# Node-update contraction with a pre-transposed update weight, and the final layer-1 feature sum moved from VectorE adds to TensorE accumulation in PSUM

A Trainium2 kernel in raw Bass, reviewed for correctness before it was run.

## The reference

~~~python
import numpy as np
import jax
import jax.numpy as jnp
def _softmax(x, axis=-1):
    return jax.nn.softmax(x, axis=axis)
def _gelu(x):
    return jax.nn.gelu(x, approximate=True)
def _silu(x):
    return jax.nn.silu(x)
def _sigmoid(x):
    return jax.nn.sigmoid(x)
def _layernorm(x, axis=-1, eps=1e-05):
    m = jnp.mean(x, axis=axis, keepdims=True)
    v = jnp.var(x, axis=axis, keepdims=True)
    return (x - m) / jnp.sqrt(v + eps)
def _scatter_add(tgt, idx, src, axis=0):
    return tgt.at[idx].add(src)
def _segment_sum(src, seg, n):
    return jax.ops.segment_sum(src, seg, n)
kernel_name = 'mk_gnn_resnorm_d2_gnn_r16_c14c93'
def setup_inputs(seed: int=0):
    np.random.seed(seed)
    _w = jnp.asarray
    def _rec_inputs():
        import jax
        import jax.numpy as jnp
        _gk = jax.random.key(seed)
        x = -0.0009044 + 1 * jax.random.normal(jax.random.fold_in(_gk, 1), (6250, 16), jnp.float32)
        src = jax.random.randint(jax.random.fold_in(_gk, 2), (200000,), 0, 6250, jnp.int32)
        dst = jnp.minimum((6250 * jax.random.uniform(jax.random.fold_in(_gk, 3), (200000,)) ** 2.0).astype(jnp.int32), 99999)
        _o = jnp.argsort(dst, stable=True)
        src = src[_o]
        dst = dst[_o]
        edge_attr_16 = -3.57403e-05 + 0.999761 * jax.random.normal(jax.random.fold_in(_gk, 12), (200000, 16), jnp.float32)
        edge_attr_8 = -5.3897e-05 + 0.999841 * jax.random.normal(jax.random.fold_in(_gk, 13), (200000, 8), jnp.float32)
        node_vec1 = -0.00472126 + 0.997171 * jax.random.normal(jax.random.fold_in(_gk, 15), (6250, 1), jnp.float32)
        return (x, src, dst, edge_attr_16, edge_attr_8, node_vec1)
    x, src, dst, edge_attr_16, edge_attr_8, node_vec1 = _rec_inputs()
    def _L0_gnn_setup():
        import jax, jax.numpy as jnp
        import numpy as np
        N_NODES = 6250
        N_EDGES = 200000
        D_NODE = 16
        D_EDGE = 8
        D_HIDDEN = 16
        key = jax.random.key(seed)
        ks = jax.random.split(key, 8)
        node_features = jax.random.normal(ks[0], (N_NODES, D_NODE), dtype=jnp.float32)
        edge_attr_e3nn = jax.random.normal(ks[1], (N_EDGES, D_EDGE), dtype=jnp.float32)
        node_attr_scalar_raw = jax.random.normal(ks[2], (N_NODES, 1), dtype=jnp.float32)
        W_msg_tp = jax.random.normal(ks[3], (D_NODE, D_EDGE, D_HIDDEN), dtype=jnp.float32)
        W_msg_lin = jax.random.normal(ks[4], (D_HIDDEN, D_HIDDEN), dtype=jnp.float32)
        W_upd_tp = jax.random.normal(ks[5], (D_NODE, D_HIDDEN, D_HIDDEN), dtype=jnp.float32)
        W_upd_lin = jax.random.normal(ks[6], (D_HIDDEN, D_NODE), dtype=jnp.float32)
        edge_index = jax.random.randint(ks[7], (2, N_EDGES), 0, N_NODES, dtype=jnp.int64)
        return {'node_features': node_features, 'edge_attr_e3nn': edge_attr_e3nn, 'node_attr_scalar_raw': node_attr_scalar_raw, 'W_msg_tp': W_msg_tp, 'W_msg_lin': W_msg_lin, 'W_upd_tp': W_upd_tp, 'W_upd_lin': W_upd_lin, 'edge_index': edge_index}
    _L0_gnn_all = _L0_gnn_setup()
    _L0_gnn_in = {k: v for k, v in _L0_gnn_all.items() if k in ('W_msg_tp', 'W_msg_lin', 'W_upd_tp', 'W_upd_lin')}
    del _L0_gnn_all
    def _L1_gnn_setup():
        import jax, jax.numpy as jnp
        import numpy as np
        N_NODES = 1875
        N_EDGES = 18750
        IN_FEATS = 16
        OUT_FEATS = 16
        EDGE_DIM = 16
        key = jax.random.key(seed)
        ks = jax.random.split(key, 8)
        feat = jax.random.normal(ks[0], (N_NODES, IN_FEATS), dtype=jnp.float32)
        efeat = jax.random.normal(ks[1], (N_EDGES, EDGE_DIM), dtype=jnp.float32)
        W_msg = jax.random.normal(ks[2], (EDGE_DIM, IN_FEATS * OUT_FEATS), dtype=jnp.float32) * 0.1
        b_msg = jnp.zeros((IN_FEATS * OUT_FEATS,), dtype=jnp.float32)
        W_attn = jax.random.normal(ks[3], (EDGE_DIM, IN_FEATS * OUT_FEATS), dtype=jnp.float32) * 0.1
        b_attn = jnp.zeros((IN_FEATS * OUT_FEATS,), dtype=jnp.float32)
        src = jax.random.randint(ks[4], (N_EDGES,), 0, N_NODES, dtype=jnp.int32)
        dst = jax.random.randint(ks[5], (N_EDGES,), 0, N_NODES, dtype=jnp.int32)
        return {'feat': feat, 'efeat': efeat, 'W_msg': W_msg, 'b_msg': b_msg, 'W_attn': W_attn, 'b_attn': b_attn, 'src': src, 'dst': dst}
    _L1_gnn_all = _L1_gnn_setup()
    _L1_gnn_in = {k: v for k, v in _L1_gnn_all.items() if k in ('W_msg', 'b_msg', 'W_attn', 'b_attn')}
    del _L1_gnn_all
    return {'x': x, 'src': src, 'dst': dst, 'edge_attr_16': edge_attr_16, 'edge_attr_8': edge_attr_8, 'node_vec1': node_vec1, 'L0_gnn_W_msg_tp': _L0_gnn_in['W_msg_tp'], 'L0_gnn_W_msg_lin': _L0_gnn_in['W_msg_lin'], 'L0_gnn_W_upd_tp': _L0_gnn_in['W_upd_tp'], 'L0_gnn_W_upd_lin': _L0_gnn_in['W_upd_lin'], 'L1_gnn_W_msg': _L1_gnn_in['W_msg'], 'L1_gnn_b_msg': _L1_gnn_in['b_msg'], 'L1_gnn_W_attn': _L1_gnn_in['W_attn'], 'L1_gnn_b_attn': _L1_gnn_in['b_attn']}
def reference(x, src, dst, edge_attr_16, edge_attr_8, node_vec1, L0_gnn_W_msg_tp, L0_gnn_W_msg_lin, L0_gnn_W_upd_tp, L0_gnn_W_upd_lin, L1_gnn_W_msg, L1_gnn_b_msg, L1_gnn_W_attn, L1_gnn_b_attn):
    import jax
    import jax.numpy as jnp
    def _L0_gnn_ref(node_features, edge_attr_e3nn, node_attr_scalar_raw, W_msg_tp, W_msg_lin, W_upd_tp, W_upd_lin, edge_index):
        import jax, jax.numpy as jnp
        import numpy as np
        N_NODES = 6250
        N_EDGES = 200000
        D_NODE = 16
        D_EDGE = 8
        D_HIDDEN = 16
        n_nodes = node_features.shape[0]
        row = edge_index[0]
        col = edge_index[1]
        norm_msg_tp = 1.0 / np.float32(np.sqrt(D_NODE * D_EDGE))
        norm_upd_tp = 1.0 / np.float32(np.sqrt(D_NODE * D_HIDDEN))
        norm_lin = 1.0 / np.float32(np.sqrt(D_HIDDEN))
        x_j = node_features[col]
        m = jnp.einsum('ei,ej,ijh->eh', x_j, edge_attr_e3nn, W_msg_tp) * norm_msg_tp
        m = jax.nn.silu(m)
        m = m @ W_msg_lin * norm_lin
        agg = jax.ops.segment_sum(m, row, num_segments=n_nodes)
        u = jnp.einsum('ni,nh,ihk->nk', node_features, agg, W_upd_tp) * norm_upd_tp
        u = jax.nn.silu(u)
        u = u @ W_upd_lin * norm_lin
        return node_features + u
    def _L1_gnn_ref(feat, efeat, W_msg, b_msg, W_attn, b_attn, src, dst):
        import jax, jax.numpy as jnp
        import numpy as np
        N_NODES = 1875
        N_EDGES = 18750
        IN_FEATS = 16
        OUT_FEATS = 16
        EDGE_DIM = 16
        N, in_f = feat.shape
        E = efeat.shape[0]
        w_m = (efeat @ W_msg + b_msg).reshape(E, in_f, -1)
        w_a = (efeat @ W_attn + b_attn).reshape(E, in_f, -1)
        h_src = feat[src][:, :, None]
        e1 = w_m * h_src
        e2 = w_a * h_src
        seg_max = jax.ops.segment_max(e2, dst, num_segments=N)
        ex = jnp.exp(e2 - seg_max[dst])
        denom = jax.ops.segment_sum(ex, dst, num_segments=N)
        attn = ex / denom[dst]
        ft = jax.ops.segment_sum(e1 * attn, dst, num_segments=N)
        return ft.sum(axis=1)
    edge_index = jnp.stack([src, dst])
    x = _layernorm(x + _L0_gnn_ref(x, edge_attr_8, node_vec1, L0_gnn_W_msg_tp, L0_gnn_W_msg_lin, L0_gnn_W_upd_tp, L0_gnn_W_upd_lin, edge_index), axis=-1)
    x = _layernorm(x + _L1_gnn_ref(x, edge_attr_16, L1_gnn_W_msg, L1_gnn_b_msg, L1_gnn_W_attn, L1_gnn_b_attn, src, dst), axis=-1)
    return x
_drawn_inputs = setup_inputs
def setup_inputs(seed=0):
    import zlib
    import numpy as np
    out = dict(_drawn_inputs(seed))
    spreads = {'L1_gnn_b_msg': (0.0, 0.1), 'L1_gnn_b_attn': (0.0, 0.1)}
    factors = {}
    for name, (base, spread) in spreads.items():
        noise = np.random.default_rng([zlib.crc32(name.encode()), seed]).standard_normal(out[name].shape)
        drawn = base * np.exp(spread * noise) if base else spread * noise
        out[name] = jnp.asarray(drawn.astype(out[name].dtype))
    for name, factor in factors.items():
        out[name] = (out[name] * factor).astype(out[name].dtype)
    return out
~~~

## The kernel before

This version passed the check below.

Parts that the change does not touch are left out, as marked.

~~~python
from contextlib import ExitStack
import concourse.bass as bass
from concourse import mybir
F32 = mybir.dt.float32
F16 = mybir.dt.float16
BF16 = mybir.dt.bfloat16
I32 = mybir.dt.int32
ALU = mybir.AluOpType
ACT = mybir.ActivationFunctionType
AX = mybir.AxisListType.X
N = 6250
E = 200000
D = 16
DE = 8
P = 125
CH = E // P
J = 8
LANES = 128
B4 = 4
ROW8, ROW16 = 1000, 2000
WORDS = 3
LO = 8
HI = -(-N // LO)
NB = -(-HI // 128)
NG = NB * LO
NPAD = NB * 128 * LO
HIP = NB * 128
C = D * D
BIG = 1.0e38
SMP = 4
SBL = CH // SMP
PL = 128
TN = -(-N // PL)
RN = 10
NEAR = 3
GP = 128
G4 = 4
NTB = 5
NT = 214
GT = 2 * NT
U = 8
MW = 15
KS = 99
EW = 51
HI3, MID2, LOW1, ONE1 = 0, 3 * D, 5 * D, 6 * D
EMPTY, NEUTRAL = GP * GT, GP * GT + 1
ROWS = GP * GT + 2
SKIP = ROWS
assert GP * GT * G4 >= E + (G4 - 1) * N and J == 2 * G4
EPS = 1e-5
FULL = N // (128 * LO)
REST = (N - FULL * 128 * LO) // LO
LAST = N - FULL * 128 * LO - REST * LO
CUT = 512
SAMPLE_STEP = 3
SEARCHES = (TN + 1) // RN
assert SEARCHES * RN == TN + 1 and PL * TN >= N
KNOWN_STEP = [SAMPLE_STEP + 1 + (n + 1) * (RN + 2) for n in range(SEARCHES)]
BLOCK_STEP = KNOWN_STEP[-1]
TOTAL_STEP = BLOCK_STEP + TN + 1 + 7
PAY_STEP = TOTAL_STEP + 6
FILL_STEP = PAY_STEP + 5
OVER_STEP = FILL_STEP + 2
KEY_STEP = OVER_STEP + 1 + 4 + 4 + 1 + 2 + 2
GROUP_STEPS = KEY_STEP + 6
def gnn(nc, x, src, dst, ea16, ea8, node_vec1, Wmt, Wml, Wut, Wul, Wm, bm, Wa, ba, out):
    ctx = ExitStack()
    with ctx:
        def sb(name, shape, dt=F32):
            return ctx.enter_context(nc.sbuf_tensor(name, shape, dt))
        def sem(name):
            return ctx.enter_context(nc.semaphore(name))
        btab = nc.dram_tensor("btab", (NPAD, DE * D), F32, kind="Internal").ap()
        x1tab = nc.dram_tensor("x1tab", (NPAD, D), F32, kind="Internal").ap()
        smax = nc.dram_tensor("smax", (ROWS, C), F32, kind="Internal").ap()
        ssum = nc.dram_tensor("ssum", (ROWS, 2 * C), F32, kind="Internal").ap()
        lasttab = nc.dram_tensor("lasttab", (NPAD,), I32, kind="Internal").ap()
        stab = nc.dram_tensor("stab", (G4 + E + G4, WORDS), I32, kind="Internal").ap()
        tab8 = nc.dram_tensor("tab8", (G4 + E + G4, DE), F32, kind="Internal").ap()
        tab16 = nc.dram_tensor("tab16", (G4 + E + G4, D), F32, kind="Internal").ap()
        etab = nc.dram_tensor("etab", (GP, NT, J * EW), I32, kind="Internal").ap()
        meta1 = nc.dram_tensor("meta1", (GP, NT, MW), I32, kind="Internal").ap()
        gtab = nc.dram_tensor("gtab", (GP * GT, 4), F32, kind="Internal").ap()
        ident = sb("ident", [128, 128])
        ones = sb("ones", [128, 128])
        iota_i = sb("iota_i", [128, HI + 16], I32)
        iota_hi = sb("iota_hi", [128, HI], F16)
        iota_lo = sb("iota_lo", [128, LO])
        iota_p = sb("iota_p", [128, 3])
        xa = sb("xa", [128, NB, LO, D])
        y = sb("y", [128, NB, LO, D])
        yc = sb("yc", [128, NB, LO, D])
        stat = sb("stat", [128, 3, NG])
        w0 = sb("w0", [128, DE * D])
        w0t = sb("w0t", [D, D * DE])
        wu = sb("wu", [128, C])
        wlin = sb("wlin", [128, 128])
        wul = sb("wul", [128, 128])
        w1 = sb("w1", [D + 1, D, 2, D])
        w1p = sb("w1p", [D + 1, 3, 2 * C], BF16)
        w1r = sb("w1r", [D + 1, 2 * C])
        w99 = sb("w99", [KS, 2 * C], BF16)
        identb = sb("identb", [128, 128], BF16)
        ends = sb("ends", [GP, 8])
        hrow = sb("hrow", [GP, 1], I32)
        lasti = sb("lasti", [128, NB, LO], I32)
        consts_made = sem("consts_made")
        inputs_in = sem("inputs_in")
        index_in = sem("index_in")
# ... lines 110 to 129 left out
        def gsb(name, shape, dt=F32):
            return groups.enter_context(nc.sbuf_tensor(name, shape, dt))
# ... lines 132 to 148 left out
        pg = groups.enter_context(nc.psum_tensor("pg", [128, 2, CUT], F32))
# ... lines 150 to 157 left out
        with ExitStack() as st:
            def tsb(name, shape, dt=F32):
                return st.enter_context(nc.sbuf_tensor(name, shape, dt))
# ... lines 161 to 192 left out
            pt = st.enter_context(nc.psum_tensor("pt", [128, 2, CUT], F32))
            pb = st.enter_context(nc.psum_tensor("pb", [128, 2, 2, CUT], F32))
            block = st.enter_context(nc.Block())
            @block.sync
            def _(sp):
                sp.dma_start(smpi[:, :], dst.rearrange("(p a e) -> p a e", p=P, a=SMP)[:, :, 0], allow_slow_non_contiguous=True).then_inc(sample_in, 16)
                sp.dma_start(srci[:, :], src.rearrange("(p e) -> p e", p=P)).then_inc(index_in, 16)
                sp.wait_ge(consts_made, 12)
# ... lines 201 to 209 left out
                sp.dma_start(w0[0:D, :], Wmt.rearrange("i j h -> i (j h)")).then_inc(inputs_in, 16)
                sp.dma_start(wu[0:D, :], Wut.rearrange("i h k -> i (h k)")).then_inc(inputs_in, 16)
                for l in range(LO):
                    s = slice(l * D, (l + 1) * D)
# ... lines 214 to 232 left out
                for h in range(2):
                    sp.wait_ge(btab_out[h], 16 * ((NB + 1 - h) // 2))
                sp.wait_ge(last_step, 7)
                sp.dma_start(lasttab[0:PL * TN].rearrange("(p t) -> p t", p=PL), lasto[:, :]).then_inc(last_out, 16)
# ... lines 237 to 283 left out
            def _(v):
# ... lines 285 to 368 left out
                v.wait_ge(w_step, 1)
                v.tensor_tensor(w1r[:, :], w1f, w1p[:, 0, :], ALU.subtract).then_inc(w_step, 1)
                v.wait_ge(w_step, 2)
                v.tensor_copy(w1p[:, 1, :], w1r[:, :]).then_inc(w_step, 1)
                v.wait_ge(w_step, 3)
                v.tensor_tensor(w1r[:, :], w1r[:, :], w1p[:, 1, :], ALU.subtract).then_inc(w_step, 1)
                v.wait_ge(w_step, 4)
                v.tensor_copy(w1p[:, 2, :], w1r[:, :]).then_inc(w_step, 1)
            @block.tensor
            def _(pe):
                pe.wait_ge(consts_made, 3)
                pe.wait_ge(g_step, SAMPLE_STEP)
                pe.matmul(pg[:, 0, 0:P * SMP], ones[0:P, :], smpd[:, :, :].rearrange("q p a -> q (p a)"),
                          start=True, stop=True).then_inc(g_pe, 1)
                pe.wait_ge(consts_made, 8)
                pe.wait_ge(inputs_in, 16 * (5 + 2 * LO + 4))
# ... lines 385 to 397 left out
                        ins = pe.matmul(pb[:, (s // 2) % 2, s % 2, r * 128:(r + 1) * 128], xt[:, 4 * s + r, :], w0t[:, :],
                                        start=True, stop=True)
                    ins.then_inc(b_made, 1)
                pe.wait_ge(g_step, TOTAL_STEP)
                pe.matmul(pg[:, 1, 0:1], tri[0:PL, :], ngf[:, 2, TN - 1:TN], start=True, stop=True).then_inc(g_pe, 1)
            @block.scalar
            def _(act):
                act.wait_ge(index_in, 16)
                act.copy(words[:, :, 2], srci[:, :]).then_inc(src_put, 1)
                act.wait_ge(inputs_in, 16 * (5 + 2 * LO + 4))
                act.copy(w0t[:, :].rearrange("i (h j) -> i h j", h=D),
                         w0[0:D, :].rearrange("i (j h) -> i h j", j=DE)).then_inc(w0_turned, 1)
                for s in range(NG // 4):
                    act.wait_ge(xt_made, s + 1)
                    act.copy(xt[0:D, 4 * s:4 * s + 4, :].rearrange("c g n -> c (g n)"), pt[0:D, s % 2, :]).then_inc(xt_copied, 1)
                for s in range(NG // 4):
                    act.wait_ge(b_made, s + 1)
                    if s >= 4:
                        act.wait_ge(btab_out[(s // 2) % 2], 16 * (s // 4))
                    act.copy(bst[:, (s // 2) % 2, (s % 2) * 4:(s % 2) * 4 + 4, :].rearrange("p l c -> p (l c)"),
                             pb[:, (s // 2) % 2, s % 2, :]).then_inc(b_copied, 1)
                act.wait_ge(near_in[(SEARCHES - 1) % NEAR], 16 * RN * ((SEARCHES - 1) // NEAR + 1))
                act.dma_start(tab8[G4:G4 + E, :].rearrange("(q e) c -> q (e c)", e=ROW8 // DE),
                              ea8.rearrange("(q e) c -> q (e c)", e=ROW8 // DE)).then_inc(tables_in, 16)
                act.dma_start(tab16[G4:G4 + E, :].rearrange("(q e) c -> q (e c)", e=ROW16 // D),
                              ea16.rearrange("(q e) c -> q (e c)", e=ROW16 // D)).then_inc(tables_in, 16)
        with ExitStack() as st:
            def tsb(name, shape, dt=F32):
                return st.enter_context(nc.sbuf_tensor(name, shape, dt))
# ... lines 427 to 447 left out
            pagg = st.enter_context(nc.psum_tensor("pagg", [128, 2, CUT], F32))
# ... lines 449 to 476 left out
            G = J // G4
# ... lines 478 to 558 left out
            def _(v):
# ... lines 560 to 641 left out
                def stationaries(k, c):
                    h = c % 2
                    v.wait_ge(used, k + 1)
                    v.wait_ge(act_done, 2 * k + 2)
                    v.tensor_tensor(res[:, h, :, :], sact[:, h, :, :], s1[:, h, :, :], ALU.subtract).then_inc(res_done, 1)
                    rest_of(k, c)
                    v.wait_ge(hi_done, k + 1)
                    for i in range(J):
# ... lines 650 to 654 left out
                        if i == 2:
                            v.wait_ge(s2_done, k + 1)
                            v.tensor_tensor(s3[:, h, :, :], res[:, h, :, :], s2[:, h, :, :], ALU.subtract).then_inc(s3_done, 1)
                            lowest_of(k, c)
                        if i == 1:
# ... lines 660 to 679 left out
                v.wait_ge(summed, 1)
                v.tensor_copy(aggt[:, 0:CUT], pagg[:, 0, :]).then_inc(agg_copied, 1)
                v.tensor_copy(aggt[:, CUT:HI], pagg[:, 1, 0:HI - CUT]).then_inc(agg_copied, 1)
            @block.scalar
            def _(act):
# ... lines 685 to 687 left out
                def middle(k, c):
                    act.wait_ge(rest_split, k + 1)
                    act.copy(split(c, MID2, LOW1).rearrange("p j (a c) -> p j a c", a=2),
                             rest[:, c % 2, :, :].unsqueeze(2).to_broadcast([LANES, J, 2, D])).then_inc(mid_split, 1)
                def one_tile(k, c, t):
                    h = c % 2
                    act.wait_ge(join_out[c], 16 * (t + 1))
                    act.wait_ge(words_in[c], 16 * (t + 1))
                    act.copy(joined[:, c, :, EW - 1], hl[:, c, :, 2]).then_inc(src_kept, 1)
                    act.wait_ge(features_in[c], 16 * (t + 1))
                    act.copy(split(c, HI3, MID2).rearrange("p j (a c) -> p j a c", a=3),
                             e16[:, c, :, :].unsqueeze(2).to_broadcast([LANES, J, 3, D])).then_inc(high_split, 1)
                    act.wait_ge(ohl_done, k + 1)
                    act.copy(ohx[:, h, :, :, :], ohl[:, h, :, :].unsqueeze(3).to_broadcast([LANES, J, LO, D])).then_inc(ohx_done, 1)
                    act.wait_ge(msg_done, k + 1)
                    act.activation(sact[:, h, :, :], msg[:, h, :, :], ACT.Silu, scale=float((D * DE) ** -0.5)).then_inc(act_done, 1)
# ... lines 704 to 711 left out
            def _(pe):
# ... lines 713 to 715 left out
                pe.wait_ge(g_step, FILL_STEP)
                pe.transpose(pg[0:4, 0, 0:128], prep[:, :], ident[:, :]).then_inc(g_pe, 1)
                pe.wait_ge(g_step, OVER_STEP)
                pe.transpose(pg[:, 1, 0:4], pre[:, 1, :], ident[0:4, 0:4]).then_inc(g_pe, 1)
                pe.wait_ge(g_step, KEY_STEP)
                pe.matmul(pg[:, 0, 0:1], shift[:, :], ends[:, 4:5], start=True, stop=True).then_inc(g_pe, 1)
                def one_tile(k, c, t):
                    h = c % 2
# ... lines 724 to 734 left out
                pe.matmul(pagg[:, 1, 0:HI - CUT], zb[:, 0:128], zb[:, 0:HI - CUT], start=False, stop=True,
                          skip_group_check=True).then_inc(summed, 1)
        groups.close()
        def layer_norm(v, step, base):
            a = lambda t: t[:, :, :, :].rearrange("p b l c -> p (b l) c")
            v.tensor_reduce(stat[:, 0, :], a(y), AX, ALU.add).then_inc(step, 1)
            v.wait_ge(step, base + 1)
            v.tensor_scalar(stat[:, 1, :], stat[:, 0, :], 1.0 / D, None, ALU.mult).then_inc(step, 1)
            v.wait_ge(step, base + 2)
            v.tensor_tensor(a(yc), a(y), stat[:, 1, :].unsqueeze(2).to_broadcast([128, NG, D]), ALU.subtract).then_inc(step, 1)
            v.wait_ge(step, base + 3)
            v.tensor_tensor(a(y), a(yc), a(yc), ALU.mult).then_inc(step, 1)
            v.wait_ge(step, base + 4)
            v.tensor_reduce(stat[:, 0, :], a(y), AX, ALU.add).then_inc(step, 1)
            v.wait_ge(step, base + 5)
            v.tensor_scalar(stat[:, 1, :], stat[:, 0, :], 1.0 / D, EPS, ALU.mult, ALU.add).then_inc(step, 1)
            return base + 6
        def layer_norm_end(v, step, base, root):
# ... lines 753 to 755 left out
            v.wait_ge(step, base + 1)
            v.tensor_tensor(a(y), a(yc), stat[:, 0, :].unsqueeze(2).to_broadcast([128, NG, D]), ALU.mult).then_inc(step, 1)
            return base + 2
        with ExitStack() as st:
            def tsb(name, shape, dt=F32):
                return st.enter_context(nc.sbuf_tensor(name, shape, dt))
# ... lines 762 to 766 left out
            pa = st.enter_context(nc.psum_tensor("pa", [128, 2, CUT], F32))
            pc = st.enter_context(nc.psum_tensor("pc", [128, 2, CUT], F32))
            pu = st.enter_context(nc.psum_tensor("pu", [128, 2, CUT], F32))
            pv = st.enter_context(nc.psum_tensor("pv", [128, 2, CUT], F32))
# ... lines 771 to 781 left out
            block = st.enter_context(nc.Block())
            def bank(t, b):
                return t[:, b // 4, (b % 4) * 128:(b % 4) * 128 + 128]
            @block.tensor
            def _(pe):
                for b in range(NB):
                    ins = pe.matmul(bank(pa, b), aggt[:, b * 128:(b + 1) * 128], wlin[:, :], start=True, stop=True)
                ins.then_inc(agg_made, 1)
                for s in range(NG // 2):
                    if s >= 2:
                        pe.wait_ge(prod_done, s - 1)
                    for r in range(2):
                        ins = pe.matmul(pc[:, s % 2, r * C:(r + 1) * C], xt[:, 2 * s + r, :], wu[0:D, :], start=True, stop=True)
                    ins.then_inc(c_made, 1)
                pe.wait_ge(us_done, 1)
                for b in range(NB):
                    ins = pe.transpose(bank(pu, b), us[:, b, :, :].rearrange("p l c -> p (l c)"), ident[:, :])
                ins.then_inc(ut_made, 1)
                pe.wait_ge(ut_copied, 1)
                for b in range(NB):
                    ins = pe.matmul(bank(pv, b), ut[:, b, :], wul[:, :], start=True, stop=True)
                ins.then_inc(v_made, 1)
            @block.vector
            def _(v):
                flat = lambda t: t[:, :, :, :].rearrange("p b l c -> p (b l c)")
                n = NB * 128
                psum_flat = lambda t: t[:, :, :].rearrange("p a c -> p (a c)")[:, 0:n]
                v.wait_ge(agg_made, 1)
                v.tensor_scalar(flat(agg), psum_flat(pa), D ** -0.5, None, ALU.mult).then_inc(agg_in, 1)
                v.wait_ge(agg_in, 1)
                ag = agg[:, :, :, :].rearrange("p b l c -> p (b l) c")
                uu = u[:, :, :, :].rearrange("p b l c -> p (b l) c")
                for s in range(NG // 2):
                    v.wait_ge(c_made, s + 1)
                    if s >= 2:
                        v.wait_ge(u_done, s - 1)
                    v.tensor_tensor(prod[:, s % 2, :, :, :], pc[:, s % 2, :].rearrange("p (r h k) -> p r h k", r=2, h=D),
                                    ag[:, 2 * s:2 * s + 2, :].unsqueeze(3).to_broadcast([128, 2, D, D]),
                                    ALU.mult).then_inc(prod_done, 1)
                    v.wait_ge(prod_done, s + 1)
                    v.tensor_reduce(uu[:, 2 * s:2 * s + 2, :], prod[:, s % 2, :, :, :].rearrange("p r h k -> p r k h"), AX,
                                    ALU.add).then_inc(u_done, 1)
                v.tensor_scalar(flat(yc), flat(xa), 2.0, None, ALU.mult).then_inc(n_step, 1)
                v.wait_ge(ut_made, 1)
                v.tensor_copy(ut[:, :, :].rearrange("p b c -> p (b c)"), psum_flat(pu)).then_inc(ut_copied, 1)
                v.wait_ge(v_made, 1)
                v.wait_ge(n_step, 1)
                v.scalar_tensor_tensor(out=flat(y), in0=psum_flat(pv), scalar=D ** -0.5, in1=flat(yc), op0=ALU.mult,
                                       op1=ALU.add).then_inc(n_step, 1)
                v.wait_ge(n_step, 2)
                base = layer_norm(v, n_step, 2)
                layer_norm_end(v, n_step, base, n_root)
            @block.scalar
            def _(act):
                act.wait_ge(u_done, NG // 2)
                act.activation(us[:, :, :, :], u[:, :, :, :], ACT.Silu, scale=float((D * D) ** -0.5)).then_inc(us_done, 1)
                act.wait_ge(n_step, 8)
                act.activation(stat[:, 2, :], stat[:, 1, :], ACT.Sqrt).then_inc(n_root, 1)
            @block.sync
            def _(sp):
                sp.wait_ge(n_step, 10)
                sp.dma_start(x1tab.rearrange("(b p l) c -> p b (l c)", p=128, l=LO),
                             y[:, :, :, :].rearrange("p b l c -> p b (l c)")).then_inc(x1_out, 16)
                sp.wait_ge(x1_out, 16)
        with ExitStack() as st:
            def tsb(name, shape, dt=F32):
                return st.enter_context(nc.sbuf_tensor(name, shape, dt))
# ... lines 849 to 857 left out
            pt = st.enter_context(nc.psum_tensor("pt1", [128, J, 128], BF16))
            gap = st.enter_context(nc.psum_tensor("gap", [128, C], F32))
            pw = st.enter_context(nc.psum_tensor("pw", [128, 4, CUT], F32))
            ps = st.enter_context(nc.psum_tensor("ps", [128, 2, CUT], F32))
# ... lines 862 to 885 left out
            H = J // 2
            MS = 5
            FIRST_NEG, SECOND_NEG, KEEP, MASKS, FORGET = 1, 2, 3, 4, 12
# ... lines 889 to 1008 left out
            def _(pe):
# ... lines 1010 to 1013 left out
                def body(t, q):
# ... lines 1015 to 1051 left out
                    if now:
                        n, b, r = now
                        pe.wait_ge(chain, MS * n + 5)
                        pe.matmul(gap[:, :], nident[:, :], state[:, b % 4, 0:C], start=False, stop=True).then_inc(gap_done, 1)
                    if done:
                        n, b, r = done
# ... lines 1058 to 1073 left out
            def _(v):
# ... lines 1075 to 1110 left out
                def most_of_first(at):
                    n, b, r = at
                    v.wait_ge(chain, MS * n + 4)
                    v.scalar_tensor_tensor(out=state[:, b % 4, 0:C], in0=state[:, b % 4, C:2 * C], scalar=word(b, SECOND_NEG),
                                           in1=top[:, 6, :], op0=ALU.add, op1=ALU.max).then_inc(chain, 1)
                def less_most(at, half):
                    n, b, r = at
                    v.wait_ge(chain, MS * n + (5 if half == 0 else 4))
                    s = work[:, b % 4, half * H:(half + 1) * H, :, 0, :]
                    v.tensor_tensor(s, s, channels(state[:, b % 4, half * C:(half + 1) * C]).unsqueeze(1).to_broadcast([GP, H, D, D]),
                                    ALU.subtract).then_inc(less, 1)
                def products(at, half):
                    n, b, r = at
                    v.wait_ge(exped, 2 * n + 2 - half)
                    w = work[:, b % 4, half * H:(half + 1) * H, :, :, :]
                    v.tensor_tensor(w[:, :, :, 1, :], w[:, :, :, 1, :], w[:, :, :, 0, :], ALU.mult).then_inc(p_done, 2)
# ... lines 1127 to 1162 left out
        with ExitStack() as st:
            def tsb(name, shape, dt=F32):
                return st.enter_context(nc.sbuf_tensor(name, shape, dt))
# ... lines 1166 to 1173 left out
            wgt = tsb("wgt", [128, 4, 2 * GP])
            run = tsb("run", [128, 4, 2 * GP])
            rowf = tsb("rowf", [GP, 4])
            nodex = tsb("nodex", [GP, 2], I32)
            nodeo = tsb("nodeo", [GP, 2], I32)
            xm = tsb("xm", [GP, 2, D])
            minv = tsb("minv", [GP, 2, D, D])
            mft = tsb("mft", [GP, 2, D])
            mstat = tsb("mstat", [GP, 3, 2])
            ym = tsb("ym", [GP, 2, D])
            ymc = tsb("ymc", [GP, 2, D])
            tab = tsb("tab", [128, NTB, LO * D, 2, D])
            ft = tsb("ft", [128, NB, LO, D])
            inv = tsb("inv", [128, 2, LO * D, D])
            least = tsb("least", [128, 1])
            pm = st.enter_context(nc.psum_tensor("pm", [128, 5, 4, 128], F32))
            tail_in = sem("merge_tail_in")
            head_in = sem("merge_head_in")
            xm_in = sem("merge_xm_in")
            nodes_made = sem("merge_nodes_made")
            least_made = sem("least_made")
            turned = sem("merge_turned")
            m_beside = sem("merge_m_beside")
            LAST_STEP = 22
            step = sem("merge_step")
            exped = sem("merge_exped")
            back = sem("merge_back")
            ht_made = sem("merge_ht_made")
            weighed = sem("merge_weighed")
            m_logged = sem("merged_logged")
            m_guessed = sem("merged_guessed")
            m_step = sem("merged_step")
            m_root = sem("merged_root")
            m_out = sem("merged_out")
            row_in = [sem(f"row_in{b}") for b in range(NTB)]
            logged = sem("logged")
            guessed = sem("guessed")
            f_step = sem("f_step")
            FS = 7
            n_step = sem("l1_norm_step")
            n_root = sem("l1_norm_root")
            block = st.enter_context(nc.Block())
            def part(s, a, f):
                c = slice(f * 128, (f + 1) * 128)
                return both[:, s, c] if a == 0 else ht[:, s, C:3 * C][:, c]
            msum = ht[:, :, C:3 * C].rearrange("p s (i a o) -> p s i a o", i=D, a=2)
            @block.sync
            def _(sp):
                sp.dma_start(ht[:, 1, 0:C], smax[0:GP * GT, :].rearrange("(p t) c -> p t c", t=GT)[:, GT - 1, :]).then_inc(tail_in, 16)
                sp.dma_start(ht[:, 1, C:3 * C], ssum[0:GP * GT, :].rearrange("(p t) c -> p t c", t=GT)[:, GT - 1, :]).then_inc(tail_in, 16)
                sp.wait_ge(n_step, 10)
                nfull = FULL * 128 * LO
                sp.dma_start(out[0:nfull, :].rearrange("(b p l) c -> p b (l c)", p=128, l=LO),
                             y[:, 0:FULL, :, :].rearrange("p b l c -> p b (l c)")).then_inc(out_out, 16)
                sp.dma_start(out[nfull:nfull + REST * LO, :].rearrange("(p l) c -> p (l c)", l=LO),
                             y[0:REST, FULL, :, :].rearrange("p l c -> p (l c)")).then_inc(out_out, 16)
                sp.dma_start(out[N - LAST:N, :].rearrange("(p l) c -> p (l c)", l=LAST),
                             y[REST:REST + 1, FULL, 0:LAST, :].rearrange("p l c -> p (l c)")).then_inc(out_out, 16)
                sp.wait_ge(out_out, 48)
            @block.gpsimd
            def _(g):
                at = bass.IndirectOffsetOnAxis(ap=hrow[:, 0:1], axis=0)
                g.indirect_dma_start(ht[:, 0, 0:C], None, smax, at).then_inc(head_in, 16)
                g.indirect_dma_start(ht[:, 0, C:3 * C], None, ssum, at).then_inc(head_in, 16)
                for b in range(NB):
                    if b >= NTB:
                        g.wait_ge(f_step, FS * (b - NTB + 1))
                    for l in range(LO):
                        g.indirect_dma_start(tab[:, b % NTB, l * D:(l + 1) * D, :, :].rearrange("p i a o -> p (i a o)"), None,
                                             ssum,
                                             bass.IndirectOffsetOnAxis(ap=lasti[:, b, l:l + 1], axis=0)).then_inc(row_in[b % NTB], 16)
                    if b == 0:
                        g.wait_ge(nodes_made, 2)
                        for s in range(2):
                            g.indirect_dma_start(xm[:, s, :], None, x1tab,
                                                 bass.IndirectOffsetOnAxis(ap=nodex[:, s:s + 1], axis=0)).then_inc(xm_in, 16)
                g.wait_ge(m_step, 12)
                g.wait_ge(out_out, 48)
                for s in range(2):
# ... lines 1253 to 1265 left out
                            n += 1
                pe.wait_ge(step, 2)
                for s in range(2):
                    ins = pe.matmul(pm[:, 4, s, :], ones[:, :], kd[:, s, :], start=True, stop=True)
                ins.then_inc(turned, 1)
                pe.wait_ge(step, LAST_STEP)
                n = 0
                for f in range(4):
                    for s in range(2):
                        ins = pe.transpose(pm[:, n // 4, n % 4, :], run[:, f, :].rearrange("c (p s) -> c p s", s=2)[:, :, s], ident[:, :])
                        n += 1
                ins.then_inc(back, 1)
            @block.vector
            def _(v):
                def sums_of_heads_and_tails():
                    for s in range(2):
                        v.tensor_scalar(kd[:, s, :], ident[0:GP, 0:GP], ends[:, s:s + 1], None, ALU.mult).then_inc(step, 1)
                    v.tensor_copy(nodex[:, :], ends[:, 0:2]).then_inc(nodes_made, 1)
                    v.tensor_tensor(rowf[:, 0:1], ends[:, 0:1], ends[:, 1:2], ALU.not_equal).then_inc(step, 1)
                    v.tensor_tensor(rowf[:, 1:2], ends[:, 1:2], ends[:, 2:3], ALU.not_equal).then_inc(step, 1)
                    v.tensor_scalar(rowf[:, 2:4], ends[:, 0:2], -float(N), None, ALU.add).then_inc(step, 1)
                    v.wait_ge(step, 5)
                    v.tensor_tensor(rowf[:, 0:2], rowf[:, 0:2], rowf[:, 2:4], ALU.mult).then_inc(step, 1)
                    v.wait_ge(step, 6)
                    v.tensor_scalar(nodeo[:, :], rowf[:, 0:2], float(N), None, ALU.add).then_inc(nodes_made, 1)
# ... lines 1291 to 1293 left out
                    for s in range(2):
                        v.tensor_copy(both[:, s, :].rearrange("p (i a o) -> p i a o", i=D, a=2),
                                      ht[:, s, 0:C].rearrange("p (i o) -> p i o", i=D).unsqueeze(2).to_broadcast([GP, D, 2, D])).then_inc(m_beside, 1)
                    v.wait_ge(turned, 1)
                    n = 0
# ... lines 1299 to 1317 left out
                    v.tensor_tensor(wgt[:, :, :], cs[:, 0, :, :, :].rearrange("c f p s -> c f (p s)"), top[:, :, :],
                                    ALU.subtract).then_inc(step, 1)
                    v.wait_ge(step, 20)
                    v.tensor_tensor(dec[:, :, 1:], dec[:, :, 1:], top[:, :, 1:], ALU.subtract).then_inc(step, 1)
                def seq(a, f):
                    return cs[:, a, f, :, :].rearrange("c p s -> c (p s)")
# ... lines 1324 to 1336 left out
                def merged_features():
# ... lines 1338 to 1345 left out
                    v.wait_ge(m_step, 3)
                    v.tensor_reduce(mft[:, :, :], t.rearrange("p s i o -> p s o i"), AX, ALU.add).then_inc(m_step, 1)
                    v.wait_ge(xm_in, 32)
                    v.wait_ge(m_step, 4)
                    v.tensor_tensor(ym[:, :, :], xm[:, :, :], mft[:, :, :], ALU.subtract).then_inc(m_step, 1)
                    v.wait_ge(m_step, 5)
                    v.tensor_reduce(mstat[:, 0, :], ym[:, :, :], AX, ALU.add).then_inc(m_step, 1)
                    v.wait_ge(m_step, 6)
                    v.tensor_scalar(mstat[:, 1, :], mstat[:, 0, :], 1.0 / D, None, ALU.mult).then_inc(m_step, 1)
                    v.wait_ge(m_step, 7)
                    v.tensor_tensor(ymc[:, :, :], ym[:, :, :], mstat[:, 1, :].unsqueeze(2).to_broadcast([GP, 2, D]), ALU.subtract).then_inc(m_step, 1)
                    v.wait_ge(m_step, 8)
                    v.tensor_tensor(ym[:, :, :], ymc[:, :, :], ymc[:, :, :], ALU.mult).then_inc(m_step, 1)
                    v.wait_ge(m_step, 9)
                    v.tensor_reduce(mstat[:, 0, :], ym[:, :, :], AX, ALU.add).then_inc(m_step, 1)
                    v.wait_ge(m_step, 10)
                    v.tensor_scalar(mstat[:, 1, :], mstat[:, 0, :], 1.0 / D, EPS, ALU.mult, ALU.add).then_inc(m_step, 1)
                def merged_end():
                    v.wait_ge(m_root, 1)
                    v.reciprocal(mstat[:, 0, :], mstat[:, 2, :]).then_inc(n_step, 1)
                    v.wait_ge(n_step, 1)
                    v.tensor_tensor(ym[:, :, :], ymc[:, :, :], mstat[:, 0, :].unsqueeze(2).to_broadcast([GP, 2, D]), ALU.mult).then_inc(m_step, 1)
                def features(b):
                    s, t = tab[:, b % NTB, :, 0, :], tab[:, b % NTB, :, 1, :]
                    v.wait_ge(row_in[b % NTB], 16 * LO * (b // NTB + 1))
                    v.wait_ge(guessed, b + 1)
                    halves = [slice(h * LO * D // 2, (h + 1) * LO * D // 2) for h in range(2)]
                    for x in (t, s):
                        for h in halves:
                            ins = v.tensor_tensor(x[:, h], x[:, h], inv[:, b % 2, h, :], ALU.mult)
                        ins.then_inc(f_step, 1)
                    v.wait_ge(f_step, FS * b + 2)
                    for h in halves:
                        ins = v.scalar_tensor_tensor(out=t[:, h], in0=s[:, h], scalar=-2.0, in1=t[:, h], op0=ALU.add, op1=ALU.mult)
                    ins.then_inc(f_step, 1)
                    t = t.rearrange("p (l i) o -> p l i o", i=D)
                    for n, half in enumerate((8, 4, 2)):
                        v.wait_ge(f_step, FS * b + 3 + n)
                        v.tensor_tensor(t[:, :, 0:half, :], t[:, :, 0:half, :], t[:, :, half:2 * half, :], ALU.add).then_inc(f_step, 1)
                    v.wait_ge(f_step, FS * b + 6)
                    v.tensor_tensor(ft[:, b, :, :], t[:, :, 0, :], t[:, :, 1, :], ALU.add).then_inc(f_step, 1)
                v.memset(least[:, :], 1.0e-30).then_inc(least_made, 1)
                sums_of_heads_and_tails()
                features(0)
                scan_of_sums()
                features(1)
                rows_back()
                features(2)
                features(3)
                merged_features()
                features(4)
                merged_end()
                for b in range(5, NB):
                    features(b)
                v.wait_ge(f_step, FS * NB)
                v.tensor_tensor(y[:, :, :, :], y[:, :, :, :], ft[:, :, :, :], ALU.subtract).then_inc(n_step, 1)
                v.wait_ge(n_step, 2)
                base = layer_norm(v, n_step, 2)
                layer_norm_end(v, n_step, base, n_root)
            @block.scalar
            def _(act):
                def guess(b):
                    act.wait_ge(row_in[b % NTB], 16 * LO * (b // NTB + 1))
                    if b >= 2:
                        act.wait_ge(f_step, FS * (b - 2) + 3)
                    act.activation(inv[:, b % 2, :, :], tab[:, b % NTB, :, 0, :], ACT.Ln, bias=least[:, :]).then_inc(logged, 1)
                    act.wait_ge(logged, b + 1)
                    act.activation(inv[:, b % 2, :, :], inv[:, b % 2, :, :], ACT.Exp, scale=-1.0).then_inc(guessed, 1)
# ... lines 1414 to 1427 left out
                for b in range(4, NB):
                    guess(b)
                act.wait_ge(n_step, 8)
                act.activation(stat[:, 2, :], stat[:, 1, :], ACT.Sqrt).then_inc(n_root, 1)
_INS = ['x', 'src', 'dst', 'edge_attr_16', 'edge_attr_8', 'node_vec1', 'L0_gnn_W_msg_tp', 'L0_gnn_W_msg_lin',
        'L0_gnn_W_upd_tp', 'L0_gnn_W_upd_lin', 'L1_gnn_W_msg', 'L1_gnn_b_msg', 'L1_gnn_W_attn', 'L1_gnn_b_attn']
_OUTS = [((N, D), 'float32')]
def kernel(**inputs):
# ... lines 1436 to 1441 left out
    for name in _INS:
        a = _np.ascontiguousarray(inputs[name])
        arrays[f"in_{name}_dram"] = a
        args.append(nc.dram_tensor(f"in_{name}_dram", a.shape, _mybir.dt.from_np(a.dtype), kind="ExternalInput").ap())
    for i, (shape, dtype) in enumerate(_OUTS):
        dt = _mybir.dt.from_np(_np.dtype(dtype))
        args.append(nc.dram_tensor(f"out_{i}_dram", shape, dt, kind="ExternalOutput").ap())
# ... lines 1449 to 1452 left out
~~~

## The change

The change lightens VectorE work in two places. ScalarE makes a transposed copy of the update weight once, so that the layer-0 node products come out of the matmul with the contracted index innermost and the reduction reads unit-stride data. In the last stage, the four-level tree of adds over the 16 input channels becomes 16 accumulating identity matmuls per node block on the otherwise idle TensorE. The result stays in PSUM until one subtraction folds it into `y`.

~~~diff
--- before.py
+++ after.py
@@ -93,8 +93,9 @@
         stat = sb("stat", [128, 3, NG])
         w0 = sb("w0", [128, DE * D])
         w0t = sb("w0t", [D, D * DE])
         wu = sb("wu", [128, C])
+        wut = sb("wut", [D, C])
         wlin = sb("wlin", [128, 128])
         wul = sb("wul", [128, 128])
         w1 = sb("w1", [D + 1, D, 2, D])
         w1p = sb("w1p", [D + 1, 3, 2 * C], BF16)
@@ -406,8 +407,9 @@
                 act.copy(words[:, :, 2], srci[:, :]).then_inc(src_put, 1)
                 act.wait_ge(inputs_in, 16 * (5 + 2 * LO + 4))
                 act.copy(w0t[:, :].rearrange("i (h j) -> i h j", h=D),
                          w0[0:D, :].rearrange("i (j h) -> i h j", j=DE)).then_inc(w0_turned, 1)
+                act.copy(wut[:, :].rearrange("i (k h) -> i k h", k=D), wu[0:D, :].rearrange("i (h k) -> i k h", k=D))
                 for s in range(NG // 4):
                     act.wait_ge(xt_made, s + 1)
                     act.copy(xt[0:D, 4 * s:4 * s + 4, :].rearrange("c g n -> c (g n)"), pt[0:D, s % 2, :]).then_inc(xt_copied, 1)
                 for s in range(NG // 4):
@@ -790,9 +792,9 @@
                 for s in range(NG // 2):
                     if s >= 2:
                         pe.wait_ge(prod_done, s - 1)
                     for r in range(2):
-                        ins = pe.matmul(pc[:, s % 2, r * C:(r + 1) * C], xt[:, 2 * s + r, :], wu[0:D, :], start=True, stop=True)
+                        ins = pe.matmul(pc[:, s % 2, r * C:(r + 1) * C], xt[:, 2 * s + r, :], wut[:, :], start=True, stop=True)
                     ins.then_inc(c_made, 1)
                 pe.wait_ge(us_done, 1)
                 for b in range(NB):
                     ins = pe.transpose(bank(pu, b), us[:, b, :, :].rearrange("p l c -> p (l c)"), ident[:, :])
@@ -814,13 +816,13 @@
                 for s in range(NG // 2):
                     v.wait_ge(c_made, s + 1)
                     if s >= 2:
                         v.wait_ge(u_done, s - 1)
-                    v.tensor_tensor(prod[:, s % 2, :, :, :], pc[:, s % 2, :].rearrange("p (r h k) -> p r h k", r=2, h=D),
-                                    ag[:, 2 * s:2 * s + 2, :].unsqueeze(3).to_broadcast([128, 2, D, D]),
+                    v.tensor_tensor(prod[:, s % 2, :, :, :], pc[:, s % 2, :].rearrange("p (r k h) -> p r k h", r=2, h=D),
+                                    ag[:, 2 * s:2 * s + 2, :].unsqueeze(2).to_broadcast([128, 2, D, D]),
                                     ALU.mult).then_inc(prod_done, 1)
                     v.wait_ge(prod_done, s + 1)
-                    v.tensor_reduce(uu[:, 2 * s:2 * s + 2, :], prod[:, s % 2, :, :, :].rearrange("p r h k -> p r k h"), AX,
+                    v.tensor_reduce(uu[:, 2 * s:2 * s + 2, :], prod[:, s % 2, :, :, :], AX,
                                     ALU.add).then_inc(u_done, 1)
                 v.tensor_scalar(flat(yc), flat(xa), 2.0, None, ALU.mult).then_inc(n_step, 1)
                 v.wait_ge(ut_made, 1)
                 v.tensor_copy(ut[:, :, :].rearrange("p b c -> p (b c)"), psum_flat(pu)).then_inc(ut_copied, 1)
@@ -1182,12 +1184,12 @@
             mstat = tsb("mstat", [GP, 3, 2])
             ym = tsb("ym", [GP, 2, D])
             ymc = tsb("ymc", [GP, 2, D])
             tab = tsb("tab", [128, NTB, LO * D, 2, D])
-            ft = tsb("ft", [128, NB, LO, D])
             inv = tsb("inv", [128, 2, LO * D, D])
             least = tsb("least", [128, 1])
             pm = st.enter_context(nc.psum_tensor("pm", [128, 5, 4, 128], F32))
+            pf = st.enter_context(nc.psum_tensor("pf", [128, 2, CUT], F32))
             tail_in = sem("merge_tail_in")
             head_in = sem("merge_head_in")
             xm_in = sem("merge_xm_in")
             nodes_made = sem("merge_nodes_made")
@@ -1208,9 +1210,10 @@
             row_in = [sem(f"row_in{b}") for b in range(NTB)]
             logged = sem("logged")
             guessed = sem("guessed")
             f_step = sem("f_step")
-            FS = 7
+            FS = 3
+            ft_summed = sem("ft_summed")
             n_step = sem("l1_norm_step")
             n_root = sem("l1_norm_root")
             block = st.enter_context(nc.Block())
             def part(s, a, f):
@@ -1236,9 +1239,9 @@
                 g.indirect_dma_start(ht[:, 0, 0:C], None, smax, at).then_inc(head_in, 16)
                 g.indirect_dma_start(ht[:, 0, C:3 * C], None, ssum, at).then_inc(head_in, 16)
                 for b in range(NB):
                     if b >= NTB:
-                        g.wait_ge(f_step, FS * (b - NTB + 1))
+                        g.wait_ge(ft_summed, b - NTB + 1)
                     for l in range(LO):
                         g.indirect_dma_start(tab[:, b % NTB, l * D:(l + 1) * D, :, :].rearrange("p i a o -> p (i a o)"), None,
                                              ssum,
                                              bass.IndirectOffsetOnAxis(ap=lasti[:, b, l:l + 1], axis=0)).then_inc(row_in[b % NTB], 16)
@@ -1274,8 +1277,15 @@
                     for s in range(2):
                         ins = pe.transpose(pm[:, n // 4, n % 4, :], run[:, f, :].rearrange("c (p s) -> c p s", s=2)[:, :, s], ident[:, :])
                         n += 1
                 ins.then_inc(back, 1)
+                for b in range(NB):
+                    pe.wait_ge(f_step, FS * (b + 1))
+                    t = tab[:, b % NTB, :, 1, :].rearrange("p (l i) o -> p l i o", i=D)
+                    for i in range(D):
+                        ins = pe.matmul(pf[:, b // 4, (b % 4) * 128:(b % 4 + 1) * 128], ident[:, :], t[:, :, i, :],
+                                        start=i == 0, stop=i == D - 1)
+                    ins.then_inc(ft_summed, 1)
             @block.vector
             def _(v):
                 def sums_of_heads_and_tails():
                     for s in range(2):
@@ -1377,14 +1387,8 @@
                     v.wait_ge(f_step, FS * b + 2)
                     for h in halves:
                         ins = v.scalar_tensor_tensor(out=t[:, h], in0=s[:, h], scalar=-2.0, in1=t[:, h], op0=ALU.add, op1=ALU.mult)
                     ins.then_inc(f_step, 1)
-                    t = t.rearrange("p (l i) o -> p l i o", i=D)
-                    for n, half in enumerate((8, 4, 2)):
-                        v.wait_ge(f_step, FS * b + 3 + n)
-                        v.tensor_tensor(t[:, :, 0:half, :], t[:, :, 0:half, :], t[:, :, half:2 * half, :], ALU.add).then_inc(f_step, 1)
-                    v.wait_ge(f_step, FS * b + 6)
-                    v.tensor_tensor(ft[:, b, :, :], t[:, :, 0, :], t[:, :, 1, :], ALU.add).then_inc(f_step, 1)
                 v.memset(least[:, :], 1.0e-30).then_inc(least_made, 1)
                 sums_of_heads_and_tails()
                 features(0)
                 scan_of_sums()
@@ -1396,10 +1400,11 @@
                 features(4)
                 merged_end()
                 for b in range(5, NB):
                     features(b)
-                v.wait_ge(f_step, FS * NB)
-                v.tensor_tensor(y[:, :, :, :], y[:, :, :, :], ft[:, :, :, :], ALU.subtract).then_inc(n_step, 1)
+                v.wait_ge(ft_summed, NB)
+                flat = y[:, :, :, :].rearrange("p b l c -> p (b l c)")
+                v.tensor_tensor(flat, flat, pf[:, :, :].rearrange("p a c -> p (a c)")[:, 0:NB * 128], ALU.subtract).then_inc(n_step, 1)
                 v.wait_ge(n_step, 2)
                 base = layer_norm(v, n_step, 2)
                 layer_norm_end(v, n_step, base, n_root)
             @block.scalar
~~~

## The check

The check is the build for the chip, then a run in the instruction-level simulator with its race detector on. The run must end, and the outputs must be finite and agree with the reference within bounds. The ways it can end:

A. it passes
B. a data race: two accesses to the same memory (SBUF, PSUM or DRAM) that nothing orders, a PSUM bank conflict among them
C. a semaphore race: a wait that different increments can meet, or an increment or clear that is not ordered with a wait and can change what the wait sees
D. deadlock or hang: instructions wait on each other for ever, whether the build finds the cycle, the simulator stops, or the run times out
E. NaN or inf turns up in an output or on the way
F. wrong values: finite, but they differ from the reference by more than the check allows
G. a read of memory that was never written or still holds another tile's data, or an access out of bounds
H. the build refuses the kernel: no space, an operand or instruction that the hardware rules do not allow, or a check of the builder such as low-precision accumulation
I. the chip stops the program with an error

## The review, before the run

**Weight copy `wut`.**
- ScalarE writes it after `act.wait_ge(inputs_in, 16 * (5 + 2 * LO + 4))`. The `wu` DMA is issued right after `w0` on the same semaphore, so the full count covers it.
- The copy carries no `then_inc`. ScalarE is FIFO, and every later `xt_copied` increment follows it. TensorE consumes `xt` in that block, and the reader is a matmul two Blocks later.
- `aggt` already crosses a Block boundary with no semaphore wait at its first matmul, so the boundary also orders engine work.

**Layout in layer 0.**
- `wut[i, k*16+h] = Wut[i, h, k]`, and both sides of the copy are [16, 16, 16].
- `pc` is then read as `p (r k h)`. `ag` is indexed (r, h), and `unsqueeze(2)` broadcasts it over k. The reduce over the last axis sums h and leaves (r, k), which matches `uu`.
- The `prod` double buffer still waits on `u_done`, `s - 1`.

**`f_step` counts.**
- `features(b)` now increments three times: t product, s product, fused step. `FS = 3` matches.
- The wait `FS * b + 2` covers both products.
- ScalarE's `FS * (b - 2) + 3` still means the third step of `features(b-2)`, after both reads of that `inv` half.
- TensorE waits `FS * (b + 1)`, so `t` is final for block b. The last value is 21, and VectorE makes 21 increments over NB = 7.
- Only VectorE increments `f_step` and only TensorE increments `ft_summed`.

**Reuse of `tab`.** Gather b ≥ 5 waits `ft_summed` ≥ b − 4, which is the last matmul on block b − 5. That matmul follows every VectorE step on the slot, and those follow ScalarE's `guessed`. No reader remains when the DMA overwrites the slot.

**Deadlock.**
- The new loop sits after `pe.wait_ge(step, LAST_STEP)` and the transposes, so the gather for block 5 now depends on the scan.
- Reaching step 22 takes the head and tail gathers, which are issued first, and ScalarE work. The visible ScalarE tail places guesses 4 and later last.
- `rows_back` needs `back`, which precedes the new loop. `features(5)` needs gather 5, then `ft_summed` ≥ 1, which needs `features(0)` and the scan, and VectorE runs both before `features(5)`. No cycle appears.

**PSUM.**
- `pm` takes 5 banks and `pf` 2, so 7 of 8 are used.
- Blocks 0–3 fill bank 0 of `pf` and 4–6 part of bank 1, in 128-column pieces.
- The Trainium skill's PSUM page says a starting matmul clears written-bits over its bank and quadrants but keeps the data. Groups run one after another, so finished columns survive. The old `bank(pa, b)` matmuls rely on the same behaviour.
- VectorE reads `pf` only after `ft_summed` reaches 7, so no bank is shared in time with TensorE writes.

**Index map.** Output column `l*16 + o` of piece b is flat offset `b*128 + l*16 + o`, the same as `y` flattened as `(b l c)`. The slice takes 896 of 1024 columns. The sign is unchanged: the fused step yields −t/s and `y` subtracts it.

**Numerics.**
- An identity matmul mixes partitions, so one inf or NaN in a padding row would poison a whole column, which the lane-wise adds did not do.
- A row with s = t = 0 gives an inverse near 1e30, products of 0 and a fused result of 0, so it stays finite. Real rows keep a sum of about one or more. Padding rows already had to gather valid rows.
- fp32 addition order changes only at rounding level.

**Space.** `wut` costs 1 KiB per partition throughout. The last stage drops the 3.5 KiB `ft`. The tile lists of the other stages are partly unseen. The change also takes one more semaphore.

**Least trusted place.** `pe.matmul(pf[...], ident[:, :], t[:, :, i, :], ...)` passes a moving operand of shape [128, 8, 16] (strides 512 and 1) against a flat [128, 128] output. The element counts agree and the pattern is legal for the engine. A builder that insists on equal shapes would refuse it. No visible matmul here uses that form.

Chances: A 0.87, B 0.02, C 0.01, D 0.01, E 0.02, F 0.02, G 0.01, H 0.03, I 0.01.
Forecast: A

## The result

The version passed the check. It also gave the right result on a Trainium2 chip.

## Which parts matter

Each of these was run through the same check:

- the change without its part at lines 410 to 794 (from `for s in range(NG // 4):`) of the kernel before: gave wrong values ("output 0 (6250, 16): relative error 1.120e+00 (under 2e-2 is asked for); farthest at (3318, 12): -2.208951473236084 for 2.5955088138580322")
- the change without its part at lines 1240 to 1278 (from `g.wait_ge(f_step, FS * (b - NTB + 1))`) of the kernel before: deadlocked ("DeadlockException: Deadlock detected! / simulate(): machine quiescent with 15 timeline(s) still parked — deadlock: /   core 0 I-7201: parked on SemWait { wait: SyncWait { sync_type: semaphore, id: 250, ant_name: Some("l1_norm_step"), wait_mode: sem_ge_imm, wait_value: Some(10), wait_reg: None }, receive_overhead_ns: 0 }")

## Why

The printed result decides the outcome: the check passed, with the race detector on, and the chip gave the right values.

**Layer 0 layout.** The copy makes `wut[i, k*16+h] = Wut[i, h, k]`. The matmul therefore leaves `pc` in the order that `rearrange("p (r k h) -> p r k h", r=2, h=D)` reads. `unsqueeze(2)` repeats `ag` over k, so the last axis of `prod` is h and the plain `tensor_reduce` sums the right index.

The first left-out run shows that the halves belong together. Its range covers the copy into `wut` and the matmul's change of operand, while the VectorE hunk below it stays. `pc` then holds (h k) but is read as (k h), which contracts a transposed weight. All shapes agree, so nothing is refused, and the run ended in "relative error 1.120e+00".

The copy has no increment of its own. It precedes the `xt_copied` copies on the same in-order engine, and its reader sits in a later `nc.Block()`. The race detector accepted this. Which of the two orders it credited is not shown.

**Counts in the last stage.** With NB = 7 and `FS = 3`, `features(b)` increments `f_step` three times: t product, s product and fused step.
- TensorE's `pe.wait_ge(f_step, FS * (b + 1))` asks for 3, 6, … 21, and 21 is the total.
- ScalarE's `FS * (b - 2) + 3` is still the third step of `features(b-2)`, now its last, after both products have read `inv`.
- Had `FS` stayed 7, `v.wait_ge(f_step, FS * b + 2)` at b = 1 would ask for 9 when at most 5 increments can exist. That is not run.

**Slot reuse.** TensorE is now the last reader of a `tab` slot, and `g.wait_ge(ft_summed, b - NTB + 1)` gates the gathers for b = 5 and 6 on it. The old `f_step` wait with `FS = 3` would pass once the fused step ended, and the gather could overwrite `t` while the matmuls still read it. That slip alone is not run.

**The handover to VectorE.** The second left-out run drops the gather's new wait together with the TensorE loop. In code order VectorE meets `v.wait_ge(ft_summed, NB)` before the subtraction and the layer norm, which raise `n_step` from 1 to 10. SP's `sp.wait_ge(n_step, 10)` comes before the output DMAs. With the loop gone nothing increments `ft_summed`, so VectorE stays at its wait and SP waits for VectorE. The message names `l1_norm_step` with value 10, which fits. The other 14 parked timelines are not printed.

**No cycle in the full version.** The loop follows `pe.wait_ge(step, LAST_STEP)` and the transposes that raise `back`. Gather 5 then needs only `ft_summed` at 1, which needs `features(0)`, and VectorE runs that before the scan.

**PSUM.** `pm` takes 5 banks and `pf` 2. Each block's 16 matmuls finish before the next block's `start`. The PSUM page of the Trainium skill says that a starting matmul clears the bank's written-bits but keeps its data, so finished columns survive. With the two loops swapped, one block's `start` would clear the written-bits under another's open sum in the same bank, and that block's next matmul would overwrite the sum instead of adding to it. That is not run. The slice `[:, 0:NB * 128]` keeps VectorE off the 128 columns of `pf` that no matmul writes.

**Operand shape.** `t[:, :, i, :]` is [128, 8, 16] against a flat [128, 128] output. The build accepted it, and the values show that it is read in (l, o) order, which is the order of `y` flattened.

**Not settled.** The identity matmul would spread an inf or NaN from one partition to all. The pass shows that this did not reach the output for these inputs, not that it never can. No timing is shown.

## On a chip

A simulator pass leaves open whether the written-bits on silicon follow the simulator's rule across the seven groups that share two `pf` banks; the Trainium skill's PSUM page says that a mistake there gives wrong numbers and no error. The chip run gave the right result, which closes that for these inputs. Whether the move off VectorE saves time rests on nothing shown.

## The review in hindsight

The forecast of A was right. What decided it was counting with real numbers: three increments per `features(b)` against `FS = 3`, a last TensorE wait of 21 against 21 increments, and the chain from gather 5 through `ft_summed` at 1 back to `features(0)`.

The layout step, which worked out `wut[i, k*16+h] = Wut[i, h, k]` and followed h to the last axis, is what the first left-out run confirms. Without the copy and the new operand the values are wrong.

The place it trusted least, the [128, 8, 16] moving operand against a flat output, was accepted by the build. The review said that the element counts agree and kept the doubt at 0.03, which was fair, as no visible matmul used that form.

## What to carry to other kernels

When a weight's layout is changed so that a later reduction reads unit stride, follow the index order through producer, broadcast and reduction together: with equal dimensions a half-made change can fit every shape and give finite wrong values, as the first left-out run did. When the last step of a pipeline moves to another engine, recount the old semaphore in every wait that uses it, and move the buffer-release wait and the final consumer's wait to a semaphore that the new last reader raises. When several accumulation groups that each begin with a `start` share a PSUM bank and quadrant, check that each finishes before the next one starts.
